# A change to a kernel

A Trainium2 kernel in Tile. Each change is traced through the code before it is run; then its result is given, and at the end why.

## The inputs

The reference program's inputs, by name, type and shape:

~~~text
x: float32 [4, 512, 256]
ctx_1024: float32 [4, 512, 256]
L0_xattn_Wq: float32 [256, 32]
L0_xattn_bq: float32 [32]
L0_xattn_Wk: float32 [256, 32]
L0_xattn_bk: float32 [32]
L0_xattn_Wv: float32 [256, 32]
L0_xattn_bv: float32 [32]
L0_xattn_Wo: float32 [32, 256]
L0_xattn_bo: float32 [256]
L0_ffn_ln_gamma: float32 [256]
L0_ffn_ln_beta: float32 [256]
L0_ffn_Wr: float32 [8, 256]
L0_ffn_W12: float32 [8, 2048, 256]
L0_ffn_W3: float32 [8, 256, 1024]
L1_xattn_Wq: float32 [256, 256]
L1_xattn_bq: float32 [256]
L1_xattn_Wkv: float32 [256, 512]
L1_xattn_bkv: float32 [512]
L1_xattn_Wout: float32 [256, 256]
L1_xattn_bout: float32 [256]
L1_ffn_gate_w: float32 [15, 256]
L1_ffn_fc1_w: float32 [15, 512, 256]
L1_ffn_fc1_b: float32 [15, 512]
L1_ffn_geglu_mult: float32 [15, 256]
L1_ffn_fc2_w: float32 [15, 256, 256]
L1_ffn_fc2_b: float32 [15, 256]
L1_ffn_s_fc1_w: float32 [1024, 256]
L1_ffn_s_fc1_b: float32 [1024]
L1_ffn_s_geglu_mult: float32 [512]
L1_ffn_s_fc2_w: float32 [256, 512]
L1_ffn_s_fc2_b: float32 [256]
~~~

## The kernel

This version passes the check below. Parts that the changes do not touch are left out, as marked.

~~~python
import math
from contextlib import ExitStack
import numpy as np
import concourse.bass as bass
import concourse.tile as tile
from concourse import mybir
from concourse.masks import make_identity, make_upper_triangular
from concourse._compat import with_exitstack
F32 = mybir.dt.float32
I32 = mybir.dt.int32
AF = mybir.ActivationFunctionType
ALU = mybir.AluOpType
AX = mybir.AxisListType
ENG = mybir.EngineType
PSUM = bass.MemoryType.PSUM
DRAM = bass.MemoryType.DRAM
P = 128
B, S, D = 4, 512, 256
T = B * S
NT = T // P
TB = S // P
DC = D // P
EPS = 1e-5
ATTN = {
    0: dict(H=8, HD=4, G=1, STEP=4, HELP=(8, 8), scale=float(np.float32(1.0) / np.sqrt(np.float32(32.0)))),
    1: dict(H=16, HD=16, G=2, STEP=16, HELP=(16, 0), scale=16 ** (-0.5)),
}
E0, K0, F0 = 8, 2, 1024
CAP = max(1, math.ceil(math.ceil(T * K0 * 1.25) / E0))
CT = CAP // P
SLOTS = E0 * CAP
# ... lines 32 to 47 stand in the diff
        (eng or nc.sync).dma_start(t, src)
        return t
    def load_row(name, eng=None):
        src = a[name]
        t = const.tile([P, src.shape[1]], F32, name=name)
# ... lines 53 to 71 stand in the diff
    make_upper_triangular(nc, upper, 1.0, diag=False)
    ones = const.tile([P, P], F32, name="ones")
# ... lines 74 to 95 stand in the diff
        w12 = w0p.tile([P, DC, 2 * F0], F32, name="w12", tag="w12")
        w3 = w0p.tile([P, F0 // P, D], F32, name="w3", tag="w3")
# ... lines 98 to 110 stand in the diff
        for k in range(n):
            st = small.tile([P, 6], F32, name="st", tag="st")
            nc.vector.bn_stats(st, i[:, k, :])
            nc.vector.bn_aggr(mv[:, k, :], st)
        ve = small.tile([P, n], F32, name="ve", tag="ve")
        nc.vector.tensor_scalar(ve, mv[:, :, 1], EPS, None, ALU.add)
        sd = small.tile([P, n], F32, name="sd", tag="sd")
        nc.scalar.activation(sd, ve, AF.Sqrt)
        r = small.tile([P, n], F32, name="r", tag="r")
        nc.vector.reciprocal(r, sd)
        t = small.tile([P, n], F32, name="t", tag="t")
        nc.vector.tensor_tensor(t, ve, r, ALU.mult)
        nc.vector.tensor_tensor(t, t, r, ALU.mult)
        nc.vector.tensor_scalar(t, t, -0.5, 1.5, ALU.mult, ALU.add)
        rs = small.tile([P, n], F32, name="rs", tag="rs")
        nc.vector.tensor_tensor(rs, r, t, ALU.mult)
        for k in range(n):
# ... lines 128 to 136 stand in the diff
                nc.vector.tensor_copy(o[:, c, :], pt)
            else:
                nc.scalar.copy(o[:, c, :], pt)
    def over(t, n):
        return t.unsqueeze(2).to_broadcast([P, NT, n])
    def softmax(pool, logits, n, eps=0.0):
        m = pool.tile([P, NT], F32, name="sm_max")
        nc.vector.tensor_reduce(m, logits, AX.X, ALU.max)
        pr = pool.tile([P, NT, n], F32, name="sm_probs")
        nc.vector.tensor_tensor(pr, logits, over(m, n), ALU.subtract)
        nc.scalar.activation(pr, pr, AF.Exp)
        s = pool.tile([P, NT], F32, name="sm_sum")
        nc.vector.tensor_reduce(s, pr, AX.X, ALU.add)
        if eps:
            nc.vector.tensor_scalar(s, s, eps, None, ALU.add)
        nc.vector.reciprocal(s, s)
        nc.vector.tensor_tensor(pr, pr, over(s, n), ALU.mult)
        return pr
    def largest(pool, probs, iota, n, k):
        left = pool.tile([P, NT, n], F32, name="left")
        nc.vector.tensor_copy(left, probs)
        top, chosen, index = [], [], []
        for i in range(k):
            m = pool.tile([P, NT], F32, name=f"top{i}")
            nc.vector.tensor_reduce(m, left, AX.X, ALU.max)
            at = pool.tile([P, NT, n], F32, name=f"at{i}")
            nc.vector.tensor_tensor(at, left, over(m, n), ALU.is_equal)
            nc.vector.scalar_tensor_tensor(at, at, -float(n), iota, ALU.mult, ALU.add)
            ix = pool.tile([P, NT], F32, name=f"ix{i}")
            nc.vector.tensor_reduce(ix, at, AX.X, ALU.min)
            ch = pool.tile([P, NT, n], F32, name=f"ch{i}")
            nc.vector.tensor_tensor(ch, at, over(ix, n), ALU.is_equal)
            if i + 1 < k:
                nc.vector.scalar_tensor_tensor(left, ch, -2.0, left, ALU.mult, ALU.add)
            nc.vector.tensor_scalar(ix, ix, float(n), None, ALU.add)
            top.append(m)
            chosen.append(ch)
            index.append(ix)
        return top, chosen, index
    LEAD = 11
    def attention(L):
        p = ATTN[L]
        H, HD, G, STEP, HELP = p["H"], p["HD"], p["G"], p["STEP"], p["HELP"]
        W = {n: aw[L, n] for n in ("Wq", "Wk", "Wv", "Wo", "bq", "bk", "bv", "bo", "mask")}
        shared = L == 0
        VR = HD + 1
        pools = ExitStack()
        ap = pools.enter_context(tc.tile_pool(name=f"at{L}", bufs=2))
        wp = pools.enter_context(tc.tile_pool(name=f"atw{L}", bufs=3))
        ps_sc = pools.enter_context(tc.tile_pool(name=f"ps_sc{L}", bufs=3, space=PSUM))
        ps_av = pools.enter_context(tc.tile_pool(name=f"ps_av{L}", bufs=1, space=PSUM))
        ps_m = pools.enter_context(tc.tile_pool(name=f"ps_m{L}", bufs=1, space=PSUM))
# ... lines 189 to 194 left out
        for i in range(2):
# ... lines 196 to 198 left out
            if shared:
                r = v.rearrange("p t (h i) -> p (t h) i", i=64)
                for s in range(2):
                    at = s * (32 + VR) + HD
# ... lines 203 to 207 left out
        def normalize(b):
            xn = ap.tile([P, TB, D], F32, name="xn", tag="xn", bufs=1)
            layer_norm(xn, x[b])
            nc.gpsimd.tensor_tensor(x[b], x[b], W["bo"].unsqueeze(1).to_broadcast([P, TB, D]), ALU.add)
            xnT[b] = (xn, ap.tile([P, DC, S], F32, name="xnT", tag="xnT"))
        def turn(b, c):
            xn, t = xnT[b]
            pt = ps_m.tile([P, S], F32, name="pt", tag="misc")
# ... lines 216 to 218 left out
        def values(b, half):
# ... lines 220 to 222 left out
            pv = ps_m.tile([P, len(kts), n], F32, name="pv", tag="misc")
# ... lines 224 to 229 left out
            if shared:
                for s in range(2):
                    at = s * (32 + VR)
# ... lines 233 to 247 left out
        def project(b, g, n):
# ... lines 249 to 255 left out
            for s in range(2):
# ... lines 257 to 259 left out
                t = wp.tile([P, S], F32, name=n + "T", tag=n + "T", bufs=4)
                one = n == "k" and shared
                nc.scalar.activation(
                    t, pp, AF.Identity, bias=W["b" + n][:, 2 * g + s : 2 * g + s + 1],
                    scale=1.0 if one else W["mask"][:, s : s + 1],
                )
                (q if n == "q" else k)[b, g, s] = t
        def maximum(u, i):
            b, g, s = u
            qt, jj = divmod(i, 2)
            sc = ps_sc.tile([P, 2, S], F32, name="sc", tag="sc")
            for j2 in range(2):
                j = 2 * jj + j2
# ... lines 273 to 277 left out
            nc.vector.tensor_reduce(
                heads[:, qt, 2 * jj : 2 * jj + 2, HELP[s]], sc, AX.X, ALU.max, negate=True
            )
        def helper(u):
            b, g, s = u
            pt = ps_m.tile([P, S], F32, name="ptm", tag="misc")
            for qt in range(TB):
                nc.tensor.transpose(pt[:, qt * P : (qt + 1) * P], negmax[s][:, qt, :], ident)
            t = wp.tile([P, S], F32, name="qa", tag="qa", bufs=2)
            nc.vector.tensor_tensor(t, pt, q.pop(u), ALU.add)
            qa[u] = t
# ... lines 289 to 295 stand in the diff
                nc.tensor.matmul(
                    sc[:, j2, :], k[u][32 * j : 32 * j + 32, kt * P : (kt + 1) * P],
                    qa[u][32 * j : 32 * j + 32, :], start=True, stop=True,
                )
            t = wp.tile([P, 2, S], F32, name="es", tag="es", bufs=6)
            nc.scalar.activation(t, sc, AF.Exp, scale=p["scale"])
            es[u, kt, jj] = t
        def weigh(u, kt):
            b, g, s = u
            first, last = (s == 0, s == 1) if shared else (True, True)
            if kt == 0 and first:
                av[b, g] = ps_av.tile([P, S], F32, name="av", tag="av")
            for j in range(4):
                h = 32 * (8 * g + 2 * j + s)
                nc.tensor.matmul(
                    av[b, g][32 * j : 32 * j + 32, :], vs[b % 2][:, kt, h : h + 32],
                    es[u, kt, j // 2][:, j % 2, :],
                    start=(first and kt == 0), stop=(last and kt == TB - 1),
                )
        def divide(u):
            b, g, s = u
            avs = wp.tile([P, S], F32, name="avs", tag="avs", bufs=2)
            nc.scalar.copy(avs, av[b, g])
            def rest():
                pa = ps_m.tile([P, TB, P], F32, name="pa", tag="misc")
                for qt in range(TB):
                    nc.tensor.transpose(pa[:, qt, :], avs[:, qt * P : (qt + 1) * P], ident)
# ... lines 323 to 343 left out
        def turn_back(b, c):
            pt = ps_m.tile([P, S], F32, name="po_t", tag="misc")
# ... lines 346 to 350 left out
        def output(b, half):
# ... lines 352 to 359 left out
            xs = x[b][:, 2 * half : 2 * half + 2, :]
            nc.vector.tensor_tensor(xs, po, xs, ALU.add)
        units = [(b, g, s) for b in range(B) for g in range(G) for s in range(2)]
        N = len(units)
        U = 2 * G
        others = []
        for b in range(B):
            at = 8 * U * b - LEAD
# ... lines 368 to 370 left out
            for g in range(G):
                at = 8 * (U * b + 2 * g) - LEAD
                for i, n in enumerate("kq"):
                    others.append((at - 4 + i, lambda b=b, g=g, n=n: project(b, g, n)))
            at = 8 * U * b
            for half in range(1 if shared else 2):
                others.append((at - 3 + half, lambda b=b, half=half: values(b, half)))
            end = 8 * U * (b + 1)
# ... lines 379 to 383 left out
        for n, u in enumerate(units):
            others.append((8 * n - 2, lambda u=u: helper(u)))
            if not shared or u[2] == 1:
                others.append((8 * n + 11, lambda u=u: rest.pop(u)()))
        steps = {}
        busy = set()
        for at, f in sorted(others, key=lambda x: x[0]):
            while at in busy:
                at += 1
            busy.add(at)
            steps[at] = f
        first, last = min(steps), max(max(steps), 8 * N + 12)
        with tc.manual_schedule(engines={ENG.PE, ENG.DVE, ENG.Activation}):
            for t in range(first, last + 1):
# ... lines 398 to 402 left out
                    exponential(units[n], i)
                n, i = divmod(t - 3, 8)
                if 0 <= n < N and i % 2 == 0:
                    u = units[n]
                    weigh(u, i // 2)
                    if i == 6 and (not shared or u[2] == 1):
                        rest[u] = divide(u)
                if t in steps:
                    steps[t]()
        pools.close()
    attention(0)
    with tc.tile_pool(name="m0", bufs=1) as mp:
        xn2 = mp.tile([P, NT, D], F32, name="xn2")
        logits = mp.tile([P, NT, E0], F32, name="logits")
        with tc.tile_pool(name="m0r", bufs=2) as mr, tc.tile_pool(
            name="ps_r", bufs=2, space=PSUM
        ) as ps_r, tc.tile_pool(name="ps_l", bufs=1, space=PSUM) as ps_l:
            lg = ps_l.tile([P, NT, E0], F32, name="lg")
            for b in range(B):
                xa = mr.tile([P, TB, D], F32, name="xa", tag="xa")
                layer_norm(xa, x[b])
                xb = xn2[:, b * TB : (b + 1) * TB, :]
                layer_norm(xb, xa)
                nc.gpsimd.tensor_tensor(xb, xb, gamma.unsqueeze(1).to_broadcast([P, TB, D]), ALU.mult)
                nc.gpsimd.tensor_tensor(xb, xb, beta.unsqueeze(1).to_broadcast([P, TB, D]), ALU.add)
                xbT = mr.tile([P, DC, S], F32, name="xbT", tag="xbT")
                transpose_batch(ps_r, xbT, xb)
                for k in range(TB):
                    for c in range(DC):
                        nc.tensor.matmul(
                            lg[:, b * TB + k, :], xbT[:, c, k * P : (k + 1) * P], wr0[:, c, :],
                            start=(c == 0), stop=(c == DC - 1),
                        )
            nc.vector.tensor_scalar(logits, lg, -CLAMP, CLAMP, ALU.max, ALU.min)
            def rt(name, shape=(NT, E0)):
                return mp.tile([P, *shape], F32, name=name)
            probs = softmax(mp, logits, E0, 1e-12)
            top, chosen, index = largest(mp, probs, iota0, E0, K0)
            both = rt("both")
            nc.vector.tensor_tensor(both, chosen[0], chosen[1], ALU.add)
            flat = both.rearrange("p t e -> p (t e)")
            before = ps_r.tile([P, NT, E0], F32, name="before", tag="before", bufs=1)
            nc.tensor.matmul(before.rearrange("p t e -> p (t e)"), upper, flat, start=True, stop=True)
            total = ps_r.tile([P, NT, E0], F32, name="total", tag="total", bufs=1)
            nc.tensor.matmul(total.rearrange("p t e -> p (t e)"), ones, flat, start=True, stop=True)
            base = rt("base")
            nc.vector.memset(base[:, 0, :], 0.0)
            nc.vector.tensor_copy(base[:, 1:, :], total[:, : NT - 1, :])
            sh = 1
            while sh < NT:
                nxt = rt(f"base{sh}")
                nc.vector.tensor_copy(nxt[:, :sh, :], base[:, :sh, :])
                nc.vector.tensor_tensor(nxt[:, sh:, :], base[:, sh:, :], base[:, : NT - sh, :], ALU.add)
                base, sh = nxt, 2 * sh
# ... lines 457 to 459 left out
            for k in range(K0):
                sel = rt(f"sel{k}")
# ... lines 462 to 473 left out
                to = rt(f"to{k}", (NT,))
                nc.vector.tensor_tensor(to, slot, spare[:, k, :], ALU.subtract)
                nc.vector.tensor_tensor(to, to, kept, ALU.mult)
                nc.vector.tensor_tensor(to, to, spare[:, k, :], ALU.add)
                pi = mp.tile([P, NT], I32, name=f"pi{k}")
                nc.vector.tensor_copy(pi, to)
                put.append(pi)
                get.append(gi)
                weight.append(w)
            puts = []
            for t in range(NT):
                for k in range(K0):
                    ins = nc.gpsimd.indirect_dma_start(
                        out=slots,
                        out_offset=bass.IndirectOffsetOnAxis(ap=put[k][:, t : t + 1], axis=0),
                        in_=xn2[:, t, :],
                        in_offset=None,
                    ).ins
                    after(ins, zeros, "zeros under the rows")
                    tc.declare_no_dep(ins, group="puts", reason="disjoint rows")
                    tc.add_to_no_dep_group("puts", ins)
                    puts.append(ins)
        with tc.tile_pool(name="m0w", bufs=2) as mw, tc.tile_pool(
            name="ps_h", bufs=2, space=PSUM
        ) as ps_h, tc.tile_pool(
            name="ps_y", bufs=2, space=PSUM
# ... lines 500 to 507 stand in the diff
                )
                after(read.ins, puts, "rows in the slots")
                rT = mw.tile([P, DC, CAP], F32, name="rT", tag="rT")
                for c in range(DC):
                    pt = ps_t.tile([P, 2 * S], F32, name="prt", tag="prt")
                    for i in range(CT):
                        nc.tensor.transpose(pt[:, i * P : (i + 1) * P], rows[:, i, c * P : (c + 1) * P], ident)
                    nc.vector.tensor_copy(rT[:, c, :], pt[:, :CAP])
                ysb = mw.tile([P, CT, D], F32, name="ysb", tag="ysb")
                for lo, hi in halves:
                    n = (hi - lo) * P
                    hT = mw.tile([P, NF, 3 * P], F32, name="hT", tag="hT")
                    for f in range(NF):
                        pg = ps_h.tile([P, 3 * P], F32, name="pg", tag="pg")
                        pu = ps_h.tile([P, 3 * P], F32, name="pu", tag="pu")
                        for ph, col in ((pg, f * P), (pu, F0 + f * P)):
                            for c in range(DC):
                                nc.tensor.matmul(
                                    ph[:, :n], w12[:, c, col : col + P], rT[:, c, lo * P : hi * P],
                                    start=(c == 0), stop=(c == DC - 1),
                                )
                        sg = mw.tile([P, 3 * P], F32, name="sg", tag="sg")
                        nc.scalar.activation(sg[:, :n], pg[:, :n], AF.Silu)
                        nc.vector.tensor_tensor(hT[:, f, :n], pu[:, :n], sg[:, :n], ALU.mult)
                    for i in range(lo, hi):
                        py = ps_y.tile([P, D], F32, name="py", tag="py")
                        for f in range(NF):
                            nc.tensor.matmul(
                                py, hT[:, f, (i - lo) * P : (i - lo + 1) * P], w3[:, f, :],
                                start=(f == 0), stop=(f == NF - 1),
                            )
                        nc.any.tensor_copy(ysb[:, i, :], py)
                nc.scalar.dma_start(
                    yslots[e * CAP : (e + 1) * CAP, :].rearrange("(t p) d -> p t d", p=P), ysb
                )
        with tc.tile_pool(name="m0y", bufs=8) as my:
            for t in range(NT):
                b, i = divmod(t, TB)
                for k in range(K0):
                    yr = my.tile([P, D], F32, name="yr", tag="yr")
                    nc.gpsimd.indirect_dma_start(
                        out=yr,
                        out_offset=None,
                        in_=yslots,
                        in_offset=bass.IndirectOffsetOnAxis(ap=get[k][:, t : t + 1], axis=0),
                    )
                    nc.vector.scalar_tensor_tensor(
                        x[b][:, i, :], yr, weight[k][:, t : t + 1], x[b][:, i, :], ALU.mult, ALU.add
# ... lines 556 to 652 stand in the diff
    o = np.zeros((w.shape[0], p["G"], 4, 32), np.float32)
    o[:, :, :, : 2 * p["HD"]] = w
    return o.reshape(w.shape[0], -1)
def _units(v, L, helper):
    p = ATTN[L]
    o = np.zeros((p["G"], 2, 4, 32), np.float32)
    v = v.reshape(p["G"], 4, 2, p["HD"])
    for s in range(2):
        for r in (0, 1) if L == 0 and helper else (s,):
            o[:, s, :, r * p["STEP"] : r * p["STEP"] + p["HD"]] = v[:, :, r]
        o[:, s, :, p["HELP"][s]] = helper
    return np.ascontiguousarray(o.reshape(-1, P).T)
def _rows(w):
    return np.ascontiguousarray(w.reshape(-1, P, w.shape[1]).transpose(1, 0, 2))
def _arrays(i):
    i = {k: np.asarray(v) for k, v in i.items()}
    a = {}
    def tokens(v):
        return np.ascontiguousarray(v.reshape(B, TB, P, D).transpose(0, 2, 1, 3))
    a["x"] = tokens(i["x"])
    a["ctxT"] = np.ascontiguousarray(
        i["ctx_1024"].transpose(0, 2, 1).reshape(B, DC, P, S).transpose(0, 2, 1, 3)
    )
    kv = i["L1_xattn_Wkv"].reshape(D, -1, 2)
    bkv = i["L1_xattn_bkv"].reshape(-1, 2)
    attn = {
        0: [i[f"L0_xattn_{n}"] for n in ("Wq", "Wk", "Wv", "Wo", "bq", "bk", "bv", "bo")],
# ... lines 680 to 684 left out
    for L, (wq, wk, wv, wo, bq, bk, bv, bo) in attn.items():
        for n, w in (("Wq", wq), ("Wk", wk)):
            a[f"{n}{L}"] = _rows(_chunks(w, L))
        a[f"Wv{L}"] = _rows(wv)
        a[f"bq{L}"], a[f"bk{L}"] = _units(bq, L, 0.0), _units(bk, L, 1.0)
        a[f"mask{L}"] = _units(np.ones_like(bq), L, 0.0)[:, :2]
        a[f"bv{L}"], a[f"bo{L}"] = bv[None], bo[None]
        a[f"Wo{L}"] = _rows(wo) if L else np.pad(wo, ((0, P - wo.shape[0]), (0, 0)))[:, None]
    a["gamma"], a["beta"] = i["L0_ffn_ln_gamma"][None], i["L0_ffn_ln_beta"][None]
    a["WrT0"] = _rows(i["L0_ffn_Wr"].T)
    a["W12T"] = np.ascontiguousarray(
        i["L0_ffn_W12"].transpose(0, 2, 1).reshape(E0, DC, P, 2 * F0).transpose(0, 2, 1, 3)
    )
    a["W3T"] = np.ascontiguousarray(
        i["L0_ffn_W3"].transpose(0, 2, 1).reshape(E0, F0 // P, P, D).transpose(0, 2, 1, 3)
    )
    f = {n: i[f"L1_ffn_{n}"] for n in ("fc1_w", "fc1_b", "geglu_mult", "fc2_w", "fc2_b")}
    s = {n: i[f"L1_ffn_s_{n}"] for n in f}
    w1 = np.concatenate([f["fc1_w"], s["fc1_w"].reshape(2, 2, F1, D).transpose(1, 0, 2, 3).reshape(2, 2 * F1, D)])
# ... lines 704 to 717 stand in the diff
    from concourse.bass_utils import run_bass_kernel_spmd
    nc = bacc.Bacc("TRN2", target_bir_lowering=False, num_devices=1)
    host = {f"in_{k}_dram": v for k, v in _arrays(inputs).items()}
    a = {k[3:-5]: nc.dram_tensor(k, v.shape, F32, kind="ExternalInput").ap() for k, v in host.items()}
    out = nc.dram_tensor("out_0_dram", (B, P, TB, D), F32, kind="ExternalOutput").ap()
    with tile.TileContext(nc) as tc:
        decoder_kernel(tc, a, out)
    r = run_bass_kernel_spmd(nc, [host], core_ids=[0])
    got = np.asarray(r.results[0]["out_0_dram"])
    return np.ascontiguousarray(got.transpose(0, 2, 1, 3).reshape(B, S, D))
~~~

## The check

Each version is built for the chip and then run in the instruction-level simulator with its race detector on. The run must end, and the outputs must be finite and agree with the reference within bounds. A version can fail by a data race, a semaphore race, a deadlock, NaN or inf, wrong values, a read of memory that it has not written, or a refusal by the build. The simulator fills memory that was never written with NaN and refuses most reads of bytes that still belong to an earlier tile. Tile gives a tile its slot at its first write; tiles of one tag take their slots in the order in which the code first writes them, while other ready work may be reordered; a deadlock over slots is found when the kernel is built.

## Change 1, to the kernel above

~~~diff
--- before.py
+++ after.py
@@ -32,16 +32,26 @@
 CLAMP = 10000.0
 E1, K1, F1 = 15, 3, 256
 E1S = E1 + 2
+FC = F1 // P
+PAIR = 2 * P
+NPAIR = (T * K1 + E1 * (PAIR - 1)) // PAIR
+ROW = D + 2
+WROW = DC * 2 * F1 + 2 * FC
 @with_exitstack
 def decoder_kernel(ctx: ExitStack, tc: tile.TileContext, a: dict, out: bass.AP):
     nc = tc.nc
     const = ctx.enter_context(tc.tile_pool(name="const", bufs=1))
     small = ctx.enter_context(tc.tile_pool(name="small", bufs=4))
     dram = ctx.enter_context(tc.tile_pool(name="dram", bufs=1, space=DRAM))
+    def after(ins, earlier, reason):
+        for e in earlier:
+            tc.add_manual_dep(
+                ins, e.name,
+                mybir.DependencyInfo(mybir.DependencyClass.Sync, mybir.DependencyReason.DATA),
+                reason=reason,
+            )
     x = [const.tile([P, TB, D], F32, name=f"x{b}") for b in range(B)]
     ctxT = [const.tile([P, DC, S], F32, name=f"ctxT{b}") for b in range(B)]
-    for b in range(B):
-        nc.sync.dma_start(x[b], a["x"][b])
     def load(name, eng=None, pool=const, tag=None):
         src = a[name]
         t = pool.tile(list(src.shape), F32, name=tag or name, tag=tag or name)
@@ -53,19 +63,20 @@
         (eng or nc.sync).dma_start(t, src.to_broadcast([P, src.shape[1]]))
         return t
     aw = {}
-    for L in (0, 1):
-        eng = nc.sync if L == 0 else nc.scalar
-        for n in ("Wq", "Wk", "Wv", "bq", "bk", "mask"):
-            aw[L, n] = load(f"{n}{L}", eng)
-        if L == 0:
-            for b in range(B):
-                nc.sync.dma_start(ctxT[b], a["ctxT"][b])
-        aw[L, "bv"] = load_row(f"bv{L}", eng)
-        aw[L, "Wo"] = load(f"Wo{L}", eng)
-        aw[L, "bo"] = load_row(f"bo{L}", eng)
-    gamma = load_row("gamma", nc.scalar)
-    beta = load_row("beta", nc.scalar)
-    wr0 = load("WrT0", nc.scalar)
+    def load_attention(L, names):
+        for n in names:
+            aw[L, n] = (load_row if n in ("bv", "bo") else load)(f"{n}{L}")
+    nc.sync.dma_start(x[0], a["x"][0])
+    load_attention(0, ("Wq", "bq", "mask", "bo"))
+    nc.sync.dma_start(ctxT[0], a["ctxT"][0])
+    load_attention(0, ("Wk", "bk", "Wv", "bv", "Wo"))
+    for b in range(1, B):
+        nc.sync.dma_start(x[b], a["x"][b])
+        inputs = nc.sync.dma_start(ctxT[b], a["ctxT"][b]).ins
+    load_attention(1, ("Wq", "Wk", "Wv", "bq", "bk", "mask", "bv", "Wo", "bo"))
+    gamma, beta = load_row("gamma"), load_row("beta")
+    wr0 = load("WrT0")
+    mult1 = load("mult1")
     ident = const.tile([P, P], F32, name="ident")
     make_identity(nc, ident)
     upper = const.tile([P, P], F32, name="upper")
@@ -74,22 +85,48 @@
     nc.gpsimd.memset(ones, 1.0)
     iota0 = const.tile([P, NT, E0], F32, name="iota0")
     nc.gpsimd.iota(iota0, pattern=[[0, NT], [1, E0]], base=0, channel_multiplier=0, allow_small_or_imprecise_dtypes=True)
+    steps1 = const.tile([P, E1, T // PAIR], F32, name="steps1")
+    nc.gpsimd.iota(steps1, pattern=[[0, E1], [PAIR, T // PAIR]], base=0, channel_multiplier=0, allow_small_or_imprecise_dtypes=True)
+    earlier1 = const.tile([P, E1, E1], F32, name="earlier1")
+    nc.gpsimd.memset(earlier1, 1.0)
+    nc.gpsimd.affine_select(
+        out=earlier1, in_=earlier1, compare_op=ALU.is_gt, fill=0.0,
+        base=0, pattern=[[1, E1], [-1, E1]], channel_multiplier=0,
+    )
+    pairno = const.tile([P, NPAIR, E1], F32, name="pairno")
+    nc.gpsimd.iota(pairno, pattern=[[1, NPAIR], [0, E1]], base=0, channel_multiplier=0, allow_small_or_imprecise_dtypes=True)
+    token1 = const.tile([P, NT, K1], I32, name="token1")
+    nc.gpsimd.iota(token1, pattern=[[P, NT], [T, K1]], base=0, channel_multiplier=1)
     iota1 = const.tile([P, NT, E1], F32, name="iota1")
     nc.gpsimd.iota(iota1, pattern=[[0, NT], [1, E1]], base=0, channel_multiplier=0, allow_small_or_imprecise_dtypes=True)
     spare = const.tile([P, K0, NT], F32, name="spare")
     nc.gpsimd.iota(spare, pattern=[[T, K0], [P, NT]], base=SLOTS, channel_multiplier=1, allow_small_or_imprecise_dtypes=True)
     slots = dram.tile([SLOTS + K0 * T, D], F32, name="slots")
     yslots = dram.tile([SLOTS, D], F32, name="yslots")
-    with tc.tile_pool(name="zero", bufs=1) as zp:
-        zero = zp.tile([P, 8 * D], F32, name="zero")
-        nc.gpsimd.memset(zero, 0.0)
-        step = 8 * P
-        zeros = [
-            nc.gpsimd.dma_start(
-                slots[r : r + step, :].rearrange("(p k) d -> p (k d)", p=P), zero
-            ).ins
-            for r in range(0, SLOTS, step)
-        ]
+    xs = dram.tile([NPAIR * PAIR, ROW], F32, name="xs")
+    y1 = dram.tile([K1 * T + P, D], F32, name="y1")
+    w2s = dram.tile([E1S, P, FC * D], F32, name="w2s")
+    EB = 4
+    zp = const
+    zero = zp.tile([P, 8 * D], F32, name="zero")
+    nc.gpsimd.memset(zero, 0.0)
+    empty = zp.tile([P, EB, ROW], F32, name="empty")
+    nc.gpsimd.memset(empty, 0.0)
+    behind = zp.tile([P, EB], I32, name="behind")
+    nc.gpsimd.iota(behind, pattern=[[0, EB]], base=K1 * T, channel_multiplier=1)
+    nc.gpsimd.tensor_copy(empty[:, :, D : D + 1], behind.unsqueeze(2).bitcast(F32))
+    step = 8 * P
+    zeros, zeros1 = [], []
+    for r in range(0, SLOTS, step):
+        zeros.append(
+            nc.scalar.dma_start(slots[r : r + step, :].rearrange("(p k) d -> p (k d)", p=P), zero).ins
+        )
+        after(zeros[-1], [inputs], "loads first")
+    for r in range(0, NPAIR * PAIR, EB * P):
+        zeros1.append(
+            nc.scalar.dma_start(xs[r : r + EB * P, :].rearrange("(n p) d -> p n d", p=P), empty).ins
+        )
+        after(zeros1[-1], [inputs], "loads first")
     early = ExitStack()
     w0p = early.enter_context(tc.tile_pool(name="w0p", bufs=2))
     def load_w0(e):
@@ -98,13 +135,6 @@
         nc.sync.dma_start(w12, a["W12T"][e])
         nc.sync.dma_start(w3, a["W3T"][e])
         return w12, w3
-    def after(ins, earlier, reason):
-        for e in earlier:
-            tc.add_manual_dep(
-                ins, e.name,
-                mybir.DependencyInfo(mybir.DependencyClass.Sync, mybir.DependencyReason.DATA),
-                reason=reason,
-            )
     def layer_norm(o, i):
         n = i.shape[1]
         mv = small.tile([P, n, 2], F32, name="mv", tag="mv")
@@ -128,9 +158,9 @@
             nc.vector.tensor_scalar(
                 o[:, k, :], i[:, k, :], mv[:, k, 0:1], rs[:, k : k + 1], ALU.subtract, ALU.mult
             )
-    def transpose_batch(psp, o, i):
+    def transpose_batch(psp, o, i, tag="misc"):
         for c in range(DC):
-            pt = psp.tile([P, S], F32, name="pt", tag="misc")
+            pt = psp.tile([P, S], F32, name="pt", tag=tag)
             for k in range(TB):
                 nc.tensor.transpose(pt[:, k * P : (k + 1) * P], i[:, k, c * P : (c + 1) * P], ident)
             if c % 2 == 0:
@@ -289,7 +319,6 @@
         es = {}
         def exponential(u, i):
             kt, jj = divmod(i, 2)
-            jj = 1 - jj
             sc = ps_sc.tile([P, 2, S], F32, name="sct", tag="sc")
             for j2 in range(2):
                 j = 2 * jj + j2
@@ -500,8 +529,17 @@
         ) as ps_y, tc.tile_pool(name="ps_t", bufs=1, space=PSUM) as ps_t:
             halves = ((0, 2), (2, CT))
             NF = F0 // P
+            def scale_w2(e):
+                t = mw.tile([P, FC, D], F32, name="w2r", tag="w2r")
+                nc.sync.dma_start(t, a["fc2T"][e])
+                o = mw.tile([P, FC, D], F32, name="w2o", tag="w2o")
+                for f in range(FC):
+                    nc.scalar.mul(o[:, f, :], t[:, f, :], mult1[:, e, f : f + 1])
+                nc.sync.dma_start(w2s[e], o.rearrange("p f d -> p (f d)"))
             for e in range(E0):
                 w12, w3 = load_w0(e)
+                for i in range(e * E1S // E0, (e + 1) * E1S // E0):
+                    scale_w2(i)
                 rows = mw.tile([P, CT, D], F32, name="rows", tag="rows")
                 read = nc.scalar.dma_start(
                     rows, slots[e * CAP : (e + 1) * CAP, :].rearrange("(t p) d -> p t d", p=P)
@@ -556,97 +594,244 @@
                     )
     early.close()
     attention(1)
-    with tc.tile_pool(name="m1", bufs=1) as mp, tc.tile_pool(name="m1w", bufs=3) as mw:
-        bias1 = load("fc1b", pool=mp)
-        mult1 = load("mult1", pool=mp)
+    with tc.tile_pool(name="m1", bufs=1) as mp, tc.tile_pool(name="m1w", bufs=2) as mw, tc.tile_pool(
+        name="ps1", bufs=2, space=PSUM
+    ) as ps1:
+        routing = ExitStack()
+        mr = routing.enter_context(tc.tile_pool(name="m1r", bufs=1))
         gw = load("gateT", pool=mp)
         fc2b = load("fc2b", pool=mp)
         xT = [mp.tile([P, DC, S], F32, name=f"xT{b}") for b in range(B)]
-        comb = mp.tile([P, NT, E1S], F32, name="comb")
-        combT = mp.tile([E1S, T], F32, name="combT")
-        with tc.tile_pool(name="ps_r1", bufs=2, space=PSUM) as ps_r, tc.tile_pool(
-            name="ps_l1", bufs=1, space=PSUM
-        ) as ps_l:
-            lg = ps_l.tile([P, NT, E1], F32, name="lg1")
-            for b in range(B):
-                xn = mw.tile([P, TB, D], F32, name="xn1", tag="xn1", bufs=2)
-                layer_norm(xn, x[b])
-                transpose_batch(ps_r, xT[b], xn)
-                for k in range(TB):
+        xn1 = mr.tile([P, NT, D], F32, name="xn1")
+        comb = mp.tile([P, NT, E1 + 1], F32, name="comb")
+        combT = mp.tile([E1 + 1, T], F32, name="combT")
+        lg = ps1.tile([P, NT, E1], F32, name="lg1", tag="py")
+        for b in range(B):
+            xn = xn1[:, b * TB : (b + 1) * TB, :]
+            layer_norm(xn, x[b])
+            transpose_batch(ps1, xT[b], xn, "pt")
+            for k in range(TB):
+                t = b * TB + k
+                for c in range(DC):
+                    nc.tensor.matmul(
+                        lg[:, t, :], xT[b][:, c, k * P : (k + 1) * P], gw[:, c, :],
+                        start=(c == 0), stop=(c == DC - 1),
+                    )
+        logits = mr.tile([P, NT, E1], F32, name="logits1")
+        nc.vector.tensor_copy(logits, lg)
+        probs = softmax(mr, logits, E1)
+        top, chosen, _ = largest(mr, probs, iota1, E1, K1)
+        picked = mr.tile([P, NT, E1], F32, name="picked")
+        nc.vector.tensor_tensor(picked, chosen[0], chosen[1], ALU.add)
+        for ch in chosen[2:]:
+            nc.vector.tensor_tensor(picked, picked, ch, ALU.add)
+        flat = picked.rearrange("p t e -> p (t e)")
+        before = ps1.tile([P, NT, E1], F32, name="before1", tag="pg")
+        nc.tensor.matmul(before.rearrange("p t e -> p (t e)"), upper, flat, start=True, stop=True)
+        total = ps1.tile([P, NT, E1], F32, name="total1", tag="pv")
+        nc.tensor.matmul(total.rearrange("p t e -> p (t e)"), ones, flat, start=True, stop=True)
+        base = mr.tile([P, NT + 1, E1], F32, name="base1")
+        nc.vector.memset(base[:, 0, :], 0.0)
+        nc.vector.tensor_copy(base[:, 1:, :], total)
+        sh = 1
+        while sh < NT + 1:
+            nxt = mr.tile([P, NT + 1, E1], F32, name=f"base1_{sh}")
+            nc.vector.tensor_copy(nxt[:, :sh, :], base[:, :sh, :])
+            nc.vector.tensor_tensor(nxt[:, sh:, :], base[:, sh:, :], base[:, : NT + 1 - sh, :], ALU.add)
+            base, sh = nxt, 2 * sh
+        full = mr.tile([P, E1, T // PAIR], F32, name="full")
+        nc.vector.tensor_tensor(
+            full, base[:, NT, :].unsqueeze(2).to_broadcast([P, E1, T // PAIR]), steps1, ALU.is_gt
+        )
+        pairs = mr.tile([P, E1], F32, name="pairs")
+        nc.vector.tensor_reduce(pairs, full, AX.X, ALU.add)
+        lower = mr.tile([P, E1, E1], F32, name="lower")
+        nc.vector.tensor_tensor(
+            lower, earlier1, pairs.unsqueeze(1).to_broadcast([P, E1, E1]), ALU.mult
+        )
+        first = mr.tile([P, E1], F32, name="first")
+        nc.vector.tensor_reduce(first, lower, AX.X, ALU.add)
+        end = mr.tile([P, E1], F32, name="end")
+        nc.vector.tensor_tensor(end, first, pairs, ALU.add)
+        over1 = mr.tile([P, NPAIR, E1], F32, name="over1")
+        nc.vector.tensor_tensor(
+            over1[:1], end[:1].unsqueeze(1).to_broadcast([1, NPAIR, E1]), pairno[:1], ALU.is_le
+        )
+        pe = mr.tile([P, NPAIR], F32, name="pe")
+        nc.vector.tensor_reduce(pe[:1], over1[:1], AX.X, ALU.add)
+        nc.vector.tensor_scalar(pe[:1], pe[:1], float(E1 - 1), None, ALU.min)
+        pei = mp.tile([P, NPAIR], I32, name="pei")
+        nc.vector.tensor_copy(pei[:1], pe[:1])
+        nc.vector.tensor_scalar(first, first, float(PAIR), None, ALU.mult)
+        place = mr.tile([P, NT, E1], F32, name="place")
+        nc.vector.tensor_tensor(place, before, base[:, :NT, :], ALU.add)
+        nc.vector.tensor_tensor(place, place, first.unsqueeze(1).to_broadcast([P, NT, E1]), ALU.add)
+        put1 = []
+        for k in range(K1):
+            sel = mr.tile([P, NT, E1], F32, name=f"sel1_{k}")
+            nc.vector.tensor_tensor(sel, chosen[k], place, ALU.mult)
+            at = mr.tile([P, NT], F32, name=f"at1_{k}")
+            nc.vector.tensor_reduce(at, sel, AX.X, ALU.add)
+            pi = mr.tile([P, NT], I32, name=f"pi1_{k}")
+            nc.vector.tensor_copy(pi, at)
+            put1.append(pi)
+        s = mr.tile([P, NT], F32, name="chosen_sum")
+        nc.vector.tensor_tensor(s, top[0], top[1], ALU.add)
+        for m in top[2:]:
+            nc.vector.tensor_tensor(s, s, m, ALU.add)
+        nc.vector.tensor_scalar(s, s, 1e-20, None, ALU.add)
+        nc.vector.reciprocal(s, s)
+        w1k = mr.tile([P, K1, NT], F32, name="w1k")
+        for k in range(K1):
+            nc.vector.tensor_tensor(w1k[:, k, :], top[k], s, ALU.mult)
+        puts1 = []
+        for t in range(NT):
+            rows1 = mr.tile([P, K1, ROW], F32, name="rows1", tag="rows1", bufs=2)
+            for k in range(K1):
+                (nc.vector.tensor_copy if k == 0 else nc.scalar.copy)(rows1[:, k, :D], xn1[:, t, :])
+            nc.vector.tensor_copy(rows1[:, :, D], token1[:, t, :].bitcast(F32))
+            nc.vector.tensor_copy(rows1[:, :, D + 1], w1k[:, :, t])
+            for k in range(K1):
+                ins = nc.gpsimd.indirect_dma_start(
+                    out=xs,
+                    out_offset=bass.IndirectOffsetOnAxis(ap=put1[k][:, t : t + 1], axis=0),
+                    in_=rows1[:, k, :],
+                    in_offset=None,
+                ).ins
+                after(ins, zeros1, "empty rows under the rows")
+                tc.declare_no_dep(ins, group="puts1", reason="disjoint rows")
+                tc.add_to_no_dep_group("puts1", ins)
+                puts1.append(ins)
+        nc.vector.memset(comb[:, :, E1:], 1.0)
+        cw = comb[:, :, :E1]
+        nc.vector.tensor_tensor(cw, probs, picked, ALU.mult)
+        nc.vector.tensor_tensor(cw, cw, over(s, E1), ALU.mult)
+        for b in range(B):
+            pc = ps1.tile([P, S], F32, name="pc", tag="pt")
+            for k in range(TB):
+                nc.tensor.matmul(
+                    pc[: E1 + 1, k * P : (k + 1) * P], comb[:, b * TB + k, :], ident, start=True, stop=True
+                )
+            nc.scalar.copy(combT[:, b * S : (b + 1) * S], pc[: E1 + 1, :])
+        def weights(e, tag, bufs, pool):
+            w = pool.tile([P, WROW], F32, name=tag, tag=tag, bufs=bufs)
+            w2 = pool.tile([P, FC * D], F32, name=tag + "2", tag=tag + "2", bufs=bufs)
+            if isinstance(e, int):
+                nc.sync.dma_start(w, a["w1p"][e])
+                nc.sync.dma_start(w2, w2s[e])
+            else:
+                nc.sync.dma_start(w, a["w1p"][bass.ds(e, 1)].rearrange("o p n -> p (o n)"))
+                nc.sync.dma_start(w2, w2s[bass.ds(e, 1)].rearrange("o p n -> p (o n)"))
+            w1 = w[:, : DC * 2 * F1].rearrange("p (c n) -> p c n", c=DC)
+            return w1, w2.rearrange("p (c n) -> p c n", c=FC), w[:, DC * 2 * F1 :]
+        def hidden(aT, w1, b1, rhs, n):
+            for f in range(FC):
+                pg = ps1.tile([P, S], F32, name="pg1", tag="pg")
+                pv = ps1.tile([P, S], F32, name="pv1", tag="pv")
+                for ph, col in ((pg, F1 + f * P), (pv, f * P)):
                     for c in range(DC):
                         nc.tensor.matmul(
-                            lg[:, b * TB + k, :], xT[b][:, c, k * P : (k + 1) * P], gw[:, c, :],
+                            ph[:, :n], w1[:, c, col : col + P], rhs[:, c, :],
                             start=(c == 0), stop=(c == DC - 1),
                         )
-            logits = mp.tile([P, NT, E1], F32, name="logits1")
-            nc.vector.tensor_copy(logits, lg)
-            probs = softmax(mp, logits, E1)
-            _, chosen, _ = largest(mp, probs, iota1, E1, K1)
-            picked = mp.tile([P, NT, E1], F32, name="picked")
-            nc.vector.tensor_tensor(picked, chosen[0], chosen[1], ALU.add)
-            for ch in chosen[2:]:
-                nc.vector.tensor_tensor(picked, picked, ch, ALU.add)
-            nc.vector.memset(comb[:, :, E1:], 1.0)
-            cw = comb[:, :, :E1]
-            nc.vector.tensor_tensor(cw, probs, picked, ALU.mult)
-            s = mp.tile([P, NT], F32, name="chosen_sum")
-            nc.vector.tensor_reduce(s, cw, AX.X, ALU.add)
-            nc.vector.tensor_scalar(s, s, 1e-20, None, ALU.add)
-            nc.vector.reciprocal(s, s)
-            nc.vector.tensor_tensor(cw, cw, over(s, E1), ALU.mult)
-            for b in range(B):
-                pc = ps_r.tile([P, S], F32, name="pc", tag="misc")
-                for k in range(TB):
+                gl = mw.tile([P, S], F32, name="gl", tag="gl", bufs=2)
+                nc.scalar.activation(gl[:, :n], pg[:, :n], AF.Gelu, bias=b1[:, FC + f : FC + f + 1])
+                nc.vector.scalar_tensor_tensor(
+                    aT[:, f, :], pv[:, :n], b1[:, f : f + 1], gl[:, :n], ALU.add, ALU.mult
+                )
+        both = [weights(E1 + i, f"ws{i}", 1, mw) for i in range(2)]
+        def shared_expert(b):
+            aTs = []
+            for i, (w1, w2, b1) in enumerate(both):
+                aT = mw.tile([P, FC, S], F32, name=f"aTs{i}", tag=f"aTs{i}", bufs=1)
+                hidden(aT, w1, b1, xT[b], S)
+                aTs.append((aT, w2))
+            for k in range(TB):
+                py = ps1.tile([P, D], F32, name="py1", tag="py")
+                for i, (aT, w2) in enumerate(aTs):
+                    for f in range(FC):
+                        nc.tensor.matmul(
+                            py, aT[:, f, k * P : (k + 1) * P], w2[:, f, :],
+                            start=(i == 0 and f == 0), stop=(i == 1 and f == FC - 1),
+                        )
+                nc.vector.tensor_tensor(x[b][:, k, :], py, x[b][:, k, :], ALU.add)
+        def biases(b):
+            for k in range(TB):
+                t = b * TB + k
+                pb = ps1.tile([P, D], F32, name="pb", tag="py")
+                nc.tensor.matmul(pb, combT[:, t * P : (t + 1) * P], fc2b, start=True, stop=True)
+                nc.vector.tensor_tensor(x[b][:, k, :], pb, x[b][:, k, :], ALU.add)
+        for b in range(2):
+            shared_expert(b)
+        routing.close()
+        pairpool = ExitStack()
+        mq = pairpool.enter_context(tc.tile_pool(name="m1p", bufs=1))
+        w1s, rows1s, rTs, aT1s = {}, {}, {}, {}
+        def fetch(p):
+            e = nc.sync.value_load(pei[0:1, p : p + 1], min_val=0, max_val=E1 - 1)
+            w1s[p] = weights(e, "wp", 3, mq)
+            rows = mq.tile([P, 2, ROW], F32, name="rows", tag="rows", bufs=5)
+            read = nc.sync.dma_start(
+                rows, xs[p * PAIR : (p + 1) * PAIR, :].rearrange("(s p) d -> p s d", p=P)
+            )
+            after(read.ins, puts1, "rows in their places")
+            rows1s[p] = rows
+        def turn_pair(p):
+            pt = ps1.tile([P, DC, PAIR], F32, name="ptp", tag="pt")
+            for c in range(DC):
+                for i in range(2):
+                    nc.tensor.transpose(
+                        pt[:, c, i * P : (i + 1) * P], rows1s[p][:, i, c * P : (c + 1) * P], ident
+                    )
+            rTs[p] = mq.tile([P, DC, PAIR], F32, name="rTp", tag="rTp", bufs=2)
+            nc.vector.tensor_copy(rTs[p], pt)
+        def hidden_pair(p):
+            w1, _, b1 = w1s[p]
+            aT1s[p] = mq.tile([P, FC, PAIR], F32, name="aTp", tag="aTp", bufs=2)
+            hidden(aT1s[p], w1, b1, rTs.pop(p), PAIR)
+        adds = []
+        def output_pair(p):
+            aT, (_, w2, _), rows = aT1s.pop(p), w1s.pop(p), rows1s.pop(p)
+            py = ps1.tile([P, 2, D], F32, name="pyp", tag="py")
+            ysb = mq.tile([P, 2, D], F32, name="ysb1", tag="ysb1", bufs=4)
+            for i in range(2):
+                for f in range(FC):
                     nc.tensor.matmul(
-                        pc[:E1S, k * P : (k + 1) * P], comb[:, b * TB + k, :], ident, start=True, stop=True
-                    )
-                nc.scalar.copy(combT[:, b * S : (b + 1) * S], pc[:E1S, :])
-                for k in range(TB):
-                    pb = ps_r.tile([P, D], F32, name="pb", tag="pb")
-                    t = b * TB + k
-                    nc.tensor.matmul(pb, combT[:, t * P : (t + 1) * P], fc2b, start=True, stop=True)
-                    nc.vector.tensor_tensor(x[b][:, k, :], pb, x[b][:, k, :], ALU.add)
-        FC = F1 // P
-        with tc.tile_pool(name="ps_h1", bufs=2, space=PSUM) as ps_h, tc.tile_pool(
-            name="ps_y1", bufs=4, space=PSUM
-        ) as ps_y:
-            for e in range(E1S):
-                w1 = mw.tile([P, DC, 2 * F1], F32, name="w1", tag="w1")
-                nc.sync.dma_start(w1, a["fc1T"][e])
-                w2 = mw.tile([P, FC, D], F32, name="w2", tag="w2")
-                nc.sync.dma_start(w2, a["fc2T"][e])
-                w2m = mw.tile([P, FC, D], F32, name="w2m", tag="w2m")
-                for f in range(FC):
-                    nc.gpsimd.tensor_scalar(w2m[:, f, :], w2[:, f, :], mult1[:, e, f : f + 1], None, ALU.mult)
-                for b in range(B):
-                    aT = mw.tile([P, FC, S], F32, name="aT", tag="aT")
-                    for f in range(FC):
-                        pg = ps_h.tile([P, S], F32, name="pg1", tag="pg1")
-                        pv = ps_h.tile([P, S], F32, name="pv1", tag="pv1")
-                        for ph, col in ((pg, F1 + f * P), (pv, f * P)):
-                            for c in range(DC):
-                                nc.tensor.matmul(
-                                    ph, w1[:, c, col : col + P], xT[b][:, c, :],
-                                    start=(c == 0), stop=(c == DC - 1),
-                                )
-                        gl = mw.tile([P, S], F32, name="gl", tag="gl")
-                        nc.scalar.activation(gl, pg, AF.Gelu, bias=bias1[:, e, FC + f : FC + f + 1])
-                        nc.vector.scalar_tensor_tensor(
-                            aT[:, f, :], pv, bias1[:, e, f : f + 1], gl, ALU.add, ALU.mult
-                        )
-                    for k in range(TB):
-                        py = ps_y.tile([P, D], F32, name="py1", tag="py1")
-                        for f in range(FC):
-                            nc.tensor.matmul(
-                                py, aT[:, f, k * P : (k + 1) * P], w2m[:, f, :],
-                                start=(f == 0), stop=(f == FC - 1),
-                            )
-                        t = b * TB + k
-                        nc.vector.scalar_tensor_tensor(
-                            x[b][:, k, :], py, comb[:, t, e : e + 1], x[b][:, k, :], ALU.mult, ALU.add
-                        )
-                    if e == E1S - 1:
-                        nc.sync.dma_start(out[b], x[b])
+                        py[:, i, :], aT[:, f, i * P : (i + 1) * P], w2[:, f, :],
+                        start=(f == 0), stop=(f == FC - 1),
+                    )
+                nc.scalar.mul(ysb[:, i, :], py[:, i, :], rows[:, i, D + 1 : D + 2])
+                ins = nc.gpsimd.indirect_dma_start(
+                    out=y1,
+                    out_offset=bass.IndirectOffsetOnAxis(ap=rows[:, i, D : D + 1].bitcast(I32), axis=0),
+                    in_=ysb[:, i, :],
+                    in_offset=None,
+                ).ins
+                tc.declare_no_dep(ins, group="results1", reason="disjoint rows")
+                tc.add_to_no_dep_group("results1", ins)
+                adds.append(ins)
+        with tc.manual_schedule(engines={ENG.PE, ENG.DVE, ENG.Activation}):
+            for p in range(-2, NPAIR + 1):
+                if 0 <= p + 2 < NPAIR:
+                    fetch(p + 2)
+                if 0 <= p + 1 < NPAIR:
+                    turn_pair(p + 1)
+                if 0 <= p < NPAIR:
+                    hidden_pair(p)
+                if 0 <= p - 1 < NPAIR:
+                    output_pair(p - 1)
+        for b in range(B):
+            if b >= 2:
+                shared_expert(b)
+            biases(b)
+            for k in range(K1):
+                yr = mq.tile([P, TB, D], F32, name="yr1", tag="yr1", bufs=3)
+                r = k * T + b * S
+                read = nc.sync.dma_start(yr, y1[r : r + S, :].rearrange("(k p) d -> p k d", p=P))
+                after(read.ins, adds, "all results")
+                nc.vector.tensor_tensor(x[b], x[b], yr, ALU.add)
+            nc.sync.dma_start(out[b], x[b])
+        pairpool.close()
 def _chunks(w, L):
     p = ATTN[L]
     w = w.reshape(-1, p["G"], 4, 2 * p["HD"])
@@ -704,14 +889,13 @@
     b1 = np.concatenate([f["fc1_b"], s["fc1_b"].reshape(2, 2, F1).transpose(1, 0, 2).reshape(2, 2 * F1)])
     w2 = np.concatenate([f["fc2_w"], s["fc2_w"].reshape(D, 2, F1).transpose(1, 0, 2)])
     mult = np.concatenate([f["geglu_mult"], s["geglu_mult"].reshape(2, F1)])
-    b2 = np.zeros((E1S, D), np.float32)
-    b2[:E1], b2[E1] = f["fc2_b"], s["fc2_b"]
-    a["fc1T"] = np.ascontiguousarray(w1.transpose(0, 2, 1).reshape(E1S, DC, P, 2 * F1).transpose(0, 2, 1, 3))
-    a["fc2T"] = np.ascontiguousarray(w2.transpose(0, 2, 1).reshape(E1S, F1 // P, P, D).transpose(0, 2, 1, 3))
-    a["fc1b"] = np.ascontiguousarray(b1.reshape(E1S, 2 * F1 // P, P).transpose(2, 0, 1))
-    a["mult1"] = np.ascontiguousarray(mult.reshape(E1S, F1 // P, P).transpose(2, 0, 1))
+    def parts(v, n):
+        return v.reshape(E1S, -1, P, n).transpose(0, 2, 1, 3).reshape(E1S, P, -1)
+    a["w1p"] = np.concatenate([parts(w1.transpose(0, 2, 1), 2 * F1), parts(b1, 1)], axis=2)
+    a["fc2T"] = parts(w2.transpose(0, 2, 1), D).reshape(E1S, P, FC, D)
+    a["mult1"] = mult.reshape(E1S, FC, P).transpose(2, 0, 1)
     a["gateT"] = _rows(i["L1_ffn_gate_w"].T)
-    a["fc2b"] = b2
+    a["fc2b"] = np.concatenate([f["fc2_b"], s["fc2_b"][None]])
     return {k: np.ascontiguousarray(v) for k, v in a.items()}
 def kernel(**inputs):
     import concourse.bacc as bacc
~~~

### Trace

1. Hunks in order.
 - Constants: FC=2, PAIR=256, NPAIR=(6144+15·255)//256=9969//256=38, ROW=258, WROW=1024+4=1028. `after` moves up.
 - Loads are reordered on sync, and `inputs` names the last ctxT DMA.
 - New const tiles steps1, earlier1, pairno, token1, and `zero`, `empty`, `behind` in const. DRAM xs (9728 rows), y1 (6272 rows), w2s.
 - Fills of slots and xs move to the scalar queue.
 - `transpose_batch` gains a tag. `exponential` loses `jj = 1 - jj`.
 - `scale_w2` joins the layer-0 expert loop (tags w2r, w2o).
 - The layer-1 FFN becomes a routed gather/scatter over 38 pairs with PSUM pool ps1 (tags py, pt, pg, pv).
 - Host packs w1p, fc2T, mult1, fc2b.

2. Loads. Is every `aw` key still written before use? L0 gets Wq,bq,mask,bo,Wk,bk,Wv,bv,Wo and L1 all nine. `after` is defined before its first call. x[0..3] and ctxT[0..3] are all loaded. The scalar fills wait on `inputs`, a sync-queue load that depends on nothing of scalar, so scalar is only delayed.

3. Fill coverage. slots: SLOTS=8·640=5120, step 1024, five fills. xs: 9728/512=19 fills exactly, last r=9216, ending at 9728. `empty` is zero except column D, holding 6144+p as int32 bits, copied as fp32. These bits are subnormals; the Trainium skill does not say that a plain fp32 copy flushes them. Later `puts1` wait on `zeros1`, via `after(ins, zeros1, ...)`.

4. `jj` removal. es is keyed (u,kt,jj), and `weigh` reads `es[u, kt, j // 2]` for both values. Swapping which is produced first leaves both produced before that read at t-3, subject to the schedule line that is left out. Ring order on tag es changes with the writes; bufs stays 6. No loss of ordering appears.

5. `scale_w2`. Ranges e·17//8: 0-1, 2-3, 4-5, 6-7, 8-9, 10-11, 12-13, 14-16, so all 17 are written. `nc.scalar.mul` takes mult1[:, e, f:f+1], a [P,1] scale, legal for ScalarE. w2s is a tile, so later reads at a run-time row depend on its writers.

6. SBUF in the layer-0 expert phase, in bytes per partition.
 - x and ctxT 32768. L0 weights about 4504 (Wv taken as 32 columns). L1 about 10280. gamma/beta 2048, wr0 64, mult1 136, three square masks 1536.
 - iota0 512, steps1 480, earlier1 900, pairno 2280, token1 192, iota1 960, spare 128. zero 8192, empty 4128, behind 16. Sum 69124; small 544 by the printed lines, before padding.
 - w0p 2·(16384+8192)=49152, giving 118820. xn2 16384, giving 135204. Visible mp routing tiles about 8320, plus left-out ones of perhaps 1-2 KB.
 - m0w: (5120·3+12288+1536+2048·2)·2=66560. Total near 211.5 KB decimal against 224−16 KiB, about 208 KiB.
 
 It fits by the printed lines, narrowly. Left-out routing lines decide the remainder, so this stays an open risk rather than a finding.

7. PSUM in layer 1. Four tags × 2 bufs, each at most 2048 bytes (ptp 2·256·4=2048, pyp 2048, pc 2048, lg 960): 8 banks exactly. Attention's pools are closed by `pools.close()`. lg groups use start per token tile; a later start clears bits in the bank but not data, and each group's second matmul follows its own first, so finished groups stand.

8. Routing arithmetic. `full` counts steps 0,256,..,1792 below n, which is ceil(n/256); n at most 2048 gives 8. earlier1 keeps 1 where e−e'>0, so `first` is the exclusive sum over lower experts. `end` is computed before `first` is multiplied by 256. pe = count(end<=p), clamped to 14. Total pairs never exceed 38 by the constant's formula. The scan over 17 rows uses sh=1,2,4,8,16, and base[:, NT] is the full total. place = before+base+256·first is unique per chosen (token, expert).

9. Are unwritten bytes read? over1, pe and pei are written only on [:1], and `value_load` reads pei[0:1]. xs rows are filled, then partly overwritten, and each `fetch` waits on all puts1. y1 rows k·2048+token are each written once for 6144 placed rows; the final reads cover r=k·T+b·S..+512, all written, after `adds`. Spare rows are never read.

10. Scatter duplicates. An all-empty tile writes y1 rows 6144+p, unique inside one DMA. Across DMAs, empty tiles of different pairs write the same 128 spare rows, and group "results1" drops the dependence. Is that a race? The bytes overlap and nothing orders the writes, since DMAs on one queue are unordered per the Trainium skill's DMA page. All empty rows carry weight 0, so the data are zeros, and no one reads them. Whether the detector resolves indirect addresses inside a declared no-dependence group is not printed. This is the real doubt for B.

11. Pair pipeline. At p: fetch(p+2), turn(p+1), hidden(p), output(p−1). Tag wp2 has 3 bufs with p−1..p+2 live, so fetch(p+2) waits on output(p−1), which needs only earlier fetches; the next turn(p+2) comes after it. rows has 5 for 4 live. rTp 2 hold turn(p+1) beside hidden(p), and aTp 2 hold hidden(p) beside output(p−1). ysb1 frees when its scatter reads it. First trip p=−2 fetches 0; p=−1 fetches 1 and turns 0; last p=38 outputs 37. No cycle.

12. Bank sharing in `output_pair`: ScalarE reads py[:,0,:] while PE next writes py[:,1,:] of the same bank. Tile orders two engines on one bank, and code order PE, ACT, PE is acyclic. `scalar_tensor_tensor` has one PSUM input (pv), gl being SBUF.

13. Values. The combined bias uses comb of 16 columns and fc2b of 16 rows, the last weight 1. The two shared experts sum in one PSUM group, start only at i=0,f=0. token1 = p+128t+2048k matches the final `(k p) d -> p k d` read. w1p columns 1024..1027 are b1; b1[:, f] is value, FC+f gate, as before.

14. Layer-1 SBUF: const about 70 KB, mp 27, mw 25, mr about 55, well below the limit. routing.close precedes pairpool, and mr is the last pool opened.

15. Weighing: no printed line yields a certain fault. The riskiest new access is the scatter into shared spare rows of y1; it never touches a row that is read, and `after(read.ins, adds, "all results")` orders the reads. Next is the tight expert-phase SBUF sum. The forecast is a pass, with B and H as remaining risks.

Verdict before the run: it passes the check (chance of passing: 66 in 100).

### Result

The version failed with a data race.

~~~text
RaceCondition: Single-core race (core 0)
WRITE(y1_153) without proper synchronization with prior op WRITE(y1_153) that updates DMASW5_49 to 240, but this WRITE only waited on DMASW5_49 >= 224. Both are SDMA packets (numbered per (queue, engine) ring, over the whole run, in the order their producers registered them): prior is packet #117 on SWDGE queue 0 (qPoolDynamic) engine 8; current is packet #120 on SWDGE queue 0 (qPoolDynamic) engine 8: same ring (engine 8), but no packet from #117 up to (not including) #120 carries DMB or WB, and a bit on the later packet itself orders nothing before it. Remedy: DMB or WB on the earlier packet  [cut]
Prior Instruction I-7095 :  PL DMACopy wait:S[Activation_49]>=566 out=[dt.float32@y1_153_set:[[256, 6272], [1, 256]]] in=[dt.float32@ysb1_7083_set+256:[[512, 128], [1, 256]], dt.int32@rows_6903_set+514:[[516, 128], [1, 1]], R[Pool_last_index_7093]] queue=qPoolDynamic mode=Copy oob_is_err=True cce_op=AluOpType.bypass single_packet=False ant_dge_precooked=False  update:S[DMASW5_49]+=16
Current Instruction I-7199 :  PL DMACopy wait:S[Activation_49]>=573 out=[dt.float32@y1_153_set:[[256, 6272], [1, 256]]] in=[dt.float32@ysb1_7193_set:[[512, 128], [1, 256]], dt.int32@rows_6999_set+256:[[516, 128], [1, 1]], R[Pool_last_index_7197]] queue=qPoolDynamic mode=Copy oob_is_err=True cce_op=AluOpType.bypass single_packet=False ant_dge_precooked=False  update:S[DMASW0_49]+=16
~~~

## Trying a fix

Step 10 found this fault: `behind` gives every block the spare rows 6144+p, and "results1" removes the order. I-7095 (`i` = 1, DMASW5_49 to 240, packet #117) and I-7199 (`i` = 0, knows only 224, packet #120) both write y1_153; the message is cut.

~~~diff
--- before.py
+++ after.py
@@ -105,7 +105,7 @@
     yslots = dram.tile([SLOTS, D], F32, name="yslots")
     xs = dram.tile([NPAIR * PAIR, ROW], F32, name="xs")
-    y1 = dram.tile([K1 * T + P, D], F32, name="y1")
+    EB = 4
+    y1 = dram.tile([K1 * T + EB * P, D], F32, name="y1")
     w2s = dram.tile([E1S, P, FC * D], F32, name="w2s")
-    EB = 4
     zp = const
     zero = zp.tile([P, 8 * D], F32, name="zero")
@@ -114,5 +114,5 @@
     nc.gpsimd.memset(empty, 0.0)
     behind = zp.tile([P, EB], I32, name="behind")
-    nc.gpsimd.iota(behind, pattern=[[0, EB]], base=K1 * T, channel_multiplier=1)
+    nc.gpsimd.iota(behind, pattern=[[P, EB]], base=K1 * T, channel_multiplier=1)
     nc.gpsimd.tensor_copy(empty[:, :, D : D + 1], behind.unsqueeze(2).bitcast(F32))
     step = 8 * P
@@ -794,5 +794,5 @@
             aT, (_, w2, _), rows = aT1s.pop(p), w1s.pop(p), rows1s.pop(p)
             py = ps1.tile([P, 2, D], F32, name="pyp", tag="py")
-            ysb = mq.tile([P, 2, D], F32, name="ysb1", tag="ysb1", bufs=4)
+            ysb = mq.tile([P, 2, D], F32, name="ysb1", tag="ysb1", bufs=2)
             for i in range(2):
                 for f in range(FC):
~~~

Block 2p+i now owns spare area (2p+i) mod 4, so only pairs two apart, or a multiple of two, share rows. With two `ysb1` slots, ScalarE's first write for pair p waits for both scatters of pair p-2, and pair p's scatters wait for ScalarE. y1 grows to 6656 rows in DRAM; SBUF shrinks. The wait chain has no cycle. Risks are a detector that ignores the indirect chain, and a second fault hidden behind this one. Chance of passing: 82 in 100.

The patched version passed the check.

The run confirms that four spare areas and two `ysb1` slots remove the race; it was not run on a chip. This cures the fault: a spare row is written again only after the earlier scatter has completed. It gives up half of the `ysb1` slots. "results1" still says `reason="disjoint rows"`, which stays false for spare rows of pairs two apart, so a larger `bufs` would reopen the race unless `EB` and the areas grow with it. No run tested the three edits separately.

## Why change 1 failed

Two unordered writes to the same bytes race whatever they carry, so rows that nobody reads must be distinct or ordered too. Before the change there was no `y1`: Tile ordered VectorE's additions into `x[b]`.

By the code, only the checker objects. The DMA page of the Trainium skill agrees that writes on one ring are unordered, but the shared rows receive results multiplied by weight 0, and the final reads end at row 6144.

The trace in hindsight. Step 10 found the pair of facts that decides the case: "empty tiles of different pairs write the same 128 spare rows, and group "results1" drops the dependence". It then let the matter rest on data being zero and unread, and on doubt whether the detector resolves indirect addresses. Neither makes the writes ordered.

Step 15 closed it with `after(read.ins, adds, "all results")`, which orders the reads behind the scatters and orders no scatter behind another. The step also said no line yields a certain fault. `xs` has 9728 rows and tokens overwrite 6144, so 3584 empty rows aim at 128 destinations: the overlap is unavoidable for any input.

The layer-0 scatter, also in a no-dependence group, showed the contrast: `spare` uses `pattern=[[T, K0], [P, NT]]`, a distinct row per token and choice. Step 11 had the fact that the patched version builds on: "ysb1 frees when its scatter reads it". With 4 slots that wait reaches only the pair four back; with 2 slots and four spare areas it covers each pair that shares rows.

Step 14's "mr about 55" is too high: the printed tiles of that pool come to about 47 KB, which leaves the step's conclusion standing.

To carry over. When scatters are put in a no-dependence group as disjoint, enumerate the destination rows of the padding entries too, across all the scatters; unless a wait orders its writers, as the two `ysb1` slots do here, a shared dump row takes unordered writes even if nobody reads it.
